# A change to a kernel

A Trainium2 kernel in Tile for eight cores. Each change is traced through the code before it is run; then its result is given, and at the end why.

## The inputs

From the reference program:

~~~python
kernel_name = 'mk_seq_postln_d1_jaxref_r4_9938ad'
~~~

The reference program's inputs, by name, type and shape, before any split over the cores:

~~~text
L0_attn_x: bfloat16 [8, 1024, 256]
L0_attn_w_qkv: bfloat16 [256, 768]
L0_attn_w_out: bfloat16 [256, 256]
L0_ffn_fc1_A: bfloat16 [64, 256, 64]
L0_ffn_fc1_B: bfloat16 [64, 64, 1024]
L0_ffn_fc2_A: bfloat16 [64, 1024, 64]
L0_ffn_fc2_B: bfloat16 [64, 64, 256]
L0_ffn_fc1_logits: bfloat16 [64]
L0_ffn_fc2_logits: bfloat16 [64]
~~~

## The kernel

This version passes the check below.

~~~python
import contextlib
import numpy as np
import ml_dtypes
import concourse.bass as bass
from concourse import mybir
from concourse.libnrt import PhysicalAddress, get_dma_mask_from_physical, logical_to_physical_core_id
F32 = mybir.dt.float32
BF = mybir.dt.bfloat16
U32 = mybir.dt.uint32
ALU = mybir.AluOpType
ACTF = mybir.ActivationFunctionType
AX = mybir.AxisListType
P = 128
NT = 8
D = 256
H = 16
HD = 16
FF = 1024
NR = 8
ALL = ("core_a", "core_b", "hbm")
def input_shard_spec():
    return {
        "L0_attn_x": (ALL, None, None),
        "L0_ffn_fc1_A": (None, "core_a", None),
        "L0_ffn_fc1_B": (None, None, ("core_b", "hbm")),
        "L0_ffn_fc2_A": (None, ALL, None),
    }
C_ID, C_COS, C_SIN, C_IOTA, C_LT, C_RQ, C_I = 0, 128, 256, 384, 512, 576, 577
C_SPLIT = 578
C_CAUSAL, C_BLK = 578, 706
C_END = 842
def _tables():
    scale = float(HD ** (-0.25))
    half = HD // 2
    inv = (1.0 / np.float32(10000.0) ** (np.arange(half, dtype=np.float32) / np.float32(half))).astype(np.float32)
    fr = np.arange(NT * P, dtype=np.float32)[:, None] * inv[None, :]
    cos = np.cos(fr).astype(np.float32) * scale
    sin = np.sin(fr).astype(np.float32) * scale
    bt = np.zeros((P, C_END), np.float32)
    for t in range(NT):
        c, s = cos[t * P:(t + 1) * P], sin[t * P:(t + 1) * P]
        bt[:, C_COS + t * 16:C_COS + t * 16 + 16] = np.concatenate([c, c], 1)
        bt[:, C_SIN + t * 16:C_SIN + t * 16 + 16] = np.concatenate([-s, s], 1)
    bt[:, C_ID:C_ID + P] = np.eye(P)
    j, i = np.meshgrid(np.arange(P), np.arange(P), indexing="ij")
    bt[:, C_CAUSAL:C_CAUSAL + P] = (i >= j)
    for h in range(8):
        bt[h * 16:(h + 1) * 16, C_BLK + h * 17:C_BLK + (h + 1) * 17] = 1.0
    ii = np.arange(P)
    bt[:, C_IOTA:C_IOTA + P] = (ii % 32)[None, :]
    bt[:, C_LT:C_LT + 64] = (np.arange(64)[None, :] < ii[:, None])
    bt[:, C_RQ] = ii // 32
    bt[:, C_I] = ii
    return bt.astype(ml_dtypes.bfloat16)
def send(nc, cc, arm, sem, every, mine, out, t0, n):
    lg = arm.logical
    r = lg % NR
    phys = [logical_to_physical_core_id(lg - r + k, arm.node_id_4, trn_type="TRN2") for k in range(NR)]
    masks = [get_dma_mask_from_physical(p, phys[0]) for p in phys]
    dst = PhysicalAddress.from_phys(phys[0])
    cols = slice(t0 * D, (t0 + n) * D)
    if r:
        cc.remote_dma(every[:, r - 1, cols], mine[:, t0:t0 + n, :].rearrange("p t d -> p (t d)"), remote_sem=sem,
                      pid=dst.pnc, routing_id=dst.rid, dma_engine_mask=masks[r])
    else:
        cc.wait_entry_barrier(synchronizes=[])
        cc.wait_inc(sem, sum(m.bit_count() for m in masks[1:]), acquire=[every[:, :, cols]])
        for t in range(t0, t0 + n):
            nc.sync.dma_start(out=out[1:NR, t * P:(t + 1) * P, :].rearrange("r p d -> p r d"),
                              in_=every[:, :, t * D:(t + 1) * D])
def kernel(tc, ins, outs):
    nc = tc.nc
    x_d, wqkv_d, wout_d = ins["L0_attn_x"], ins["L0_attn_w_qkv"], ins["L0_attn_w_out"]
    a1_d, b1_d = ins["L0_ffn_fc1_A"], ins["L0_ffn_fc1_B"]
    a2_d, b2_d = ins["L0_ffn_fc2_A"], ins["L0_ffn_fc2_B"]
    lg = [ins["L0_ffn_fc1_logits"], ins["L0_ffn_fc2_logits"]]
    out = outs[0]
    bt_d = nc.inline_tensor(_tables(), name="ktab_bf")
    ENG = mybir.EngineType
    CH = [list(range(NR))]
    with (
        tc.sbuf_pool(name="pers", bufs=1) as pp,
        tc.sbuf_pool(name="work", bufs=3) as wp,
        tc.psum_pool(name="ps", bufs=1) as ps,
        contextlib.ExitStack() as es,
    ):
        es.enter_context(tc.manual_schedule(engines={ENG.PE, ENG.Activation, ENG.DVE, ENG.Pool}))
        def S(shape, dt=F32, name="s_ps"):
            return ps.tile(shape, dt, name=name, tag="S", bufs=4)
        def O(shape, dt=F32, name="o_ps"):
            return ps.tile(shape, dt, name=name, tag="O", bufs=3)
        tmp = {}
        lrow = pp.tile([64, 2, 64], BF, name="lrow")
        cst = pp.tile([P, 3], F32, name="cst")
        ones = pp.tile([64, P], F32, name="ones")
        bt = pp.tile([P, C_END], BF, name="bt")
        x_sb = pp.tile([P, NT, D], BF, name="x_sb")
        wqkv = pp.tile([P, 2, 768], BF, name="wqkv")
        wout = pp.tile([P, 2, D], BF, name="wout")
        xv = x_d[0].rearrange("(t p) d -> p t d", p=P)
        nc.sync.dma_start(out=x_sb[:, 0:2], in_=xv[:, 0:2])
        nc.scalar.dma_start(out=bt[:, 0:C_SPLIT], in_=bt_d[:, 0:C_SPLIT])
        nc.sync.dma_start(out=wqkv[:], in_=wqkv_d.rearrange("(a p) n -> p a n", p=P))
        for s in range(2):
            nc.gpsimd.dma_start(out=lrow[:, s, :], in_=lg[s].rearrange("(o k) -> o k", o=1).to_broadcast([64, 64]))
        nc.sync.dma_start(out=x_sb[:, 2:4], in_=xv[:, 2:4])
        nc.scalar.dma_start(out=bt[:, C_SPLIT:C_END], in_=bt_d[:, C_SPLIT:C_END])
        nc.sync.dma_start(out=x_sb[:, 4:8], in_=xv[:, 4:8])
        nc.sync.dma_start(out=wout[:], in_=wout_d.rearrange("(a p) n -> p a n", p=P))
        ident = bt[:, C_ID:C_ID + P]
        causal = bt[:, C_CAUSAL:C_CAUSAL + P]
        every = pp.tile([P, NR - 1, NT * D], BF, name="every")
        vaug = pp.tile([P, NT, H, 17], BF, name="vaug")
        qx = [pp.tile([P, 2, D], BF, name=f"qx{i}") for i in range(3)]
        nc.gpsimd.memset(cst[:, 2:3], -0.5)
        nc.gpsimd.memset(ones[:], 1.0)
        nc.gpsimd.memset(vaug[:, :, :, 16:17], 1.0)
        for q in qx:
            nc.gpsimd.memset(q[:], 0.0)
        xT = pp.tile([P, 2, NT, P], BF, name="xT")
        qT = pp.tile([P, 2, 2, NT, P], BF, name="qT")
        kT = pp.tile([P, 2, NT, P], BF, name="kT")
        ktok = pp.tile([P, NT, D], BF, name="ktok")
        def xtr(t, tag, eng):
            xt_ps = tag([P, 2, P], BF, name="xt_ps")
            for a in range(2):
                nc.tensor.transpose(xt_ps[:, a, :], x_sb[:, t, a * P:(a + 1) * P], ident)
            eng(out=xT[:, :, t, :], in_=xt_ps[:])
        lcol = pp.tile([64, 2], F32, name="lcol")
        nmax = pp.tile([64, 2], F32, name="nmax")
        gt = pp.tile([64, 2], F32, name="gt")
        eq = pp.tile([64, 2], F32, name="eq")
        rank = pp.tile([64, 2], F32, name="rank")
        ee = pp.tile([64, 2, 2], F32, name="ee")
        esel = pp.tile([64, 2], F32, name="esel")
        junk = pp.tile([64, 6, 64], F32, name="junk")
        perm = pp.tile([64, 2, P], F32, name="perm")
        permb = pp.tile([64, 2, P], BF, name="permb")
        idx = [(pp.tile([32, 1], U32, name=f"idxa{s}"), pp.tile([P, 1], U32, name=f"idxb{s}")) for s in range(2)]
        wsel = [pp.tile([P, 1], F32, name=f"w{s}") for s in range(2)]
        def topk_a():
            nc.vector.tensor_copy(out=cst[:, 0:2], in_=bt[:, C_RQ:C_RQ + 2])
            for s in range(2):
                nc.vector.scalar_tensor_tensor(out=junk[:, s], in0=lrow[:, s, :], scalar=1.0, in1=ident[0:64, 0:64],
                                               op0=ALU.mult, op1=ALU.mult, accum_out=lcol[:, s:s + 1])
            nc.vector.tensor_reduce(out=nmax[:], in_=lrow[:], axis=AX.X, op=ALU.max, negate=True)
            for s in range(2):
                nc.vector.tensor_scalar(out=junk[:, 4 + s], in0=lrow[:, s, :], scalar1=lcol[:, s:s + 1], scalar2=None,
                                        op0=ALU.is_gt, op1=ALU.add, accum_out=gt[:, s:s + 1])
                nc.vector.scalar_tensor_tensor(out=junk[:, 2 + s], in0=lrow[:, s, :], scalar=lcol[:, s:s + 1],
                                               in1=bt[0:64, C_LT:C_LT + 64], op0=ALU.is_equal, op1=ALU.mult,
                                               accum_out=eq[:, s:s + 1])
            nc.vector.tensor_tensor(out=rank[:], in0=gt[:], in1=eq[:], op=ALU.add)
            for s in range(2):
                nc.vector.tensor_scalar(out=permb[:, s, :], in0=bt[0:64, C_IOTA:C_IOTA + P], scalar1=rank[:, s:s + 1],
                                        scalar2=None, op0=ALU.is_equal)
                nc.scalar.activation(out=ee[:, s, 1:2], in_=lcol[:, s:s + 1], func=ACTF.Exp, bias=nmax[:, s:s + 1])
        def topk_b():
            pi = O([P, 2], name="pi")
            for s in range(2):
                nc.tensor.matmul(pi[:, s:s + 1], lhsT=permb[:, s, :], rhs=bt[0:64, C_I:C_I + 1], start=True, stop=True)
            for s in range(2):
                nc.vector.tensor_copy(out=idx[s][0][:], in_=pi[0:32, s:s + 1])
                nc.vector.tensor_scalar(out=idx[s][1][:], in0=pi[:, s:s + 1], scalar1=4.0, scalar2=cst[:, 0:1],
                                        op0=ALU.mult, op1=ALU.add)
        def topk_c():
            for s in range(2):
                nc.scalar.copy(out=perm[:, s, :], in_=permb[:, s, :])
                nc.vector.scalar_tensor_tensor(out=esel[:, s:s + 1], in0=rank[:, s:s + 1], scalar=31.5,
                                               in1=ee[:, s, 1:2], op0=ALU.is_lt, op1=ALU.mult)
            pw = O([P, 4], name="pw")
            for s in range(2):
                nc.tensor.matmul(pw[:, 2 * s:2 * s + 1], lhsT=perm[:, s, :], rhs=ee[:, s, 1:2], start=True, stop=True)
                nc.tensor.matmul(pw[:, 2 * s + 1:2 * s + 2], lhsT=ones[:], rhs=esel[:, s:s + 1], start=True, stop=True)
            tmp["pw"] = pw
        def topk_d():
            pw = tmp.pop("pw")
            for s in range(2):
                rs = pp.tile([P, 1], F32, name=f"rs{s}")
                nc.vector.reciprocal(out=rs[:], in_=pw[:, 2 * s + 1:2 * s + 2])
                nc.vector.tensor_tensor(out=wsel[s][:], in0=pw[:, 2 * s:2 * s + 1], in1=rs[:], op=ALU.mult)
        abig, bbig = [], []
        RUN = 8192 - 48
        def gathers():
            for s, (ad, bd) in enumerate(((a1_d, b1_d), (a2_d, b2_d))):
                idxa, idxb = idx[s]
                ab = pp.tile([P, 8192], BF, name=f"ab{s}")
                bb = pp.tile([P, 16, 256], BF, name=f"bb{s}")
                for rq in range(4):
                    nc.gpsimd.indirect_dma_start(
                        out=ab[32 * rq:32 * rq + 32, 0:RUN], out_offset=None,
                        in_=ad.rearrange("k d r -> k (d r)"),
                        in_offset=bass.IndirectOffsetOnAxis(ap=idxa[:, 0:1], axis=0),
                        element_offset=rq * 16)
                nc.gpsimd.indirect_dma_start(
                    out=bb[:].rearrange("p a b -> p (a b)"), out_offset=None,
                    in_=bd.rearrange("k (q r) f -> (k q) (r f)", q=4),
                    in_offset=bass.IndirectOffsetOnAxis(ap=idxb[:, 0:1], axis=0))
                abig.append(ab)
                bbig.append(bb)
        def qkv(t):
            qk_ps = S([P, 512], name="qk_ps")
            v_ps = O([P, 256], name="v_ps")
            for a in range(2):
                nc.tensor.matmul(qk_ps[:], lhsT=xT[:, a, t, :], rhs=wqkv[:, a, 0:512], start=(a == 0), stop=(a == 1))
            for a in range(2):
                nc.tensor.matmul(v_ps[:], lhsT=xT[:, a, t, :], rhs=wqkv[:, a, 512:768], start=(a == 0), stop=(a == 1))
            tmp["qkv", t] = (qk_ps, v_ps)
        def evac(t):
            qk_ps, v_ps = tmp.pop(("qkv", t))
            qk = wp.tile([P, 512], BF, name="qk")
            nc.scalar.copy(out=qk[:], in_=qk_ps[:])
            nc.scalar.copy(out=vaug[:, t, :, 0:16], in_=v_ps[:].rearrange("p (h e) -> p h e", h=H))
            tmp["qk", t] = qk
        def rope(t, pool_add):
            qk = tmp.pop(("qk", t))
            ta = wp.tile([P, 512], BF, name="ta")
            tb = wp.tile([P, 512], BF, name="tb")
            cosv = bt[:, C_COS + t * 16:C_COS + t * 16 + 16].unsqueeze(1).to_broadcast([P, 32, 16])
            nc.vector.tensor_tensor(out=ta[:].rearrange("p (h e) -> p h e", e=16),
                                    in0=qk[:].rearrange("p (h e) -> p h e", e=16), in1=cosv, op=ALU.mult)
            qk4 = qk[:].rearrange("p (h u e) -> p h u e", u=2, e=8)
            tb4 = tb[:].rearrange("p (h u e) -> p h u e", u=2, e=8)
            for u in range(2):
                sv = bt[:, C_SIN + t * 16 + u * 8:C_SIN + t * 16 + u * 8 + 8].unsqueeze(1).to_broadcast([P, 32, 8])
                nc.vector.tensor_tensor(out=tb4[:, :, u, :], in0=qk4[:, :, 1 - u, :], in1=sv, op=ALU.mult)
            tt = wp.tile([P, 512], BF, name="tt")
            (nc.gpsimd if pool_add else nc.vector).tensor_tensor(out=tt[:], in0=ta[:], in1=tb[:], op=ALU.add)
            tmp["tt", t] = tt
        def expo(t):
            tt = tmp["tt", t]
            te = wp.tile([P, 512], BF, name="te")
            nc.scalar.activation(out=te[:], in_=tt[:], func=ACTF.Exp)
            tmp["te", t] = te
        def elu(t):
            tt, te = tmp.pop(("tt", t)), tmp.pop(("te", t))
            t1 = wp.tile([P, 512], BF, name="t1")
            nc.vector.tensor_scalar(out=t1[:], in0=tt[:], scalar1=1.0, scalar2=None, op0=ALU.add)
            tu = wp.tile([P, 512], BF, name="tu")
            nc.vector.tensor_scalar(out=tu[:], in0=te[:], scalar1=1.0, scalar2=None, op0=ALU.min)
            q = qx[t % 3]
            for o in range(2):
                def ev(ap):
                    return ap.rearrange("p (g o e) -> p g o e", o=2, e=16)[:, :, o, :]
                nc.vector.tensor_tensor(out=ev(q[:, o, :]), in0=ev(t1[:, 0:256]), in1=ev(tu[:, 0:256]), op=ALU.max)
            nc.vector.tensor_tensor(out=ktok[:, t, :], in0=t1[:, 256:512], in1=tu[:, 256:512], op=ALU.max)
        def qktr(t):
            q = qx[t % 3]
            tr = S([P, 6, P], BF, name="tr_ps")
            for a in range(2):
                for o in range(2):
                    nc.tensor.transpose(tr[:, a * 2 + o, :], q[:, o, a * P:(a + 1) * P], ident)
                nc.tensor.transpose(tr[:, 4 + a, :], ktok[:, t, a * P:(a + 1) * P], ident)
            tmp["tr", t] = tr
        def trevac(t):
            tr = tmp.pop(("tr", t))
            nc.vector.tensor_copy(out=qT[:, :, :, t, :].rearrange("p a o k -> p (a o) k"), in_=tr[:, 0:4, :])
            nc.scalar.copy(out=kT[:, :, t, :], in_=tr[:, 4:6, :])
        def ok(t):
            return 0 <= t < NT
        def a1_period(t, mid=None):
            if ok(t + 4):
                xtr(t + 4, O, nc.scalar.copy)
            if ok(t + 2):
                qkv(t + 2)
            if ok(t + 1):
                evac(t + 1)
            if ok(t):
                rope(t, t >= 4)
                expo(t)
            if mid:
                mid()
            if ok(t - 1):
                elu(t - 1)
                qktr(t - 1)
            if ok(t - 2):
                trevac(t - 2)
        x1 = pp.tile([P, NT, D], BF, name="x1")
        eps_nh = cst[:, 2:3]
        def ln_stats(key, src_ps):
            st6 = wp.tile([P, 6], F32, name="st6")
            mv = wp.tile([P, 2], F32, name="mv")
            nc.vector.bn_stats(out=st6[:], in_=src_ps)
            nc.vector.bn_aggr(out=mv[:], in_=st6[:])
            tmp[key] = mv
        def ln_rstd(key, neg):
            mv = tmp[key]
            ve = wp.tile([P, 1], F32, name="ve")
            rstd = wp.tile([P, 1], F32, name="rstd")
            nc.gpsimd.tensor_scalar(out=ve[:], in0=mv[:, 1:2], scalar1=1e-5, scalar2=None, op0=ALU.add)
            nc.gpsimd.tensor_tensor(out=rstd[:], in0=ve[:], in1=eps_nh, op=ALU.pow)
            nmr = None
            if neg:
                nmr = wp.tile([P, 1], F32, name="nmr")
                nc.gpsimd.tensor_scalar(out=nmr[:], in0=mv[:, 0:1], scalar1=rstd[:], scalar2=-1.0, op0=ALU.mult,
                                        op1=ALU.mult)
            tmp[key] = (mv, rstd, nmr)
        def scores(t):
            sc = [S([P, 2, 2, P], name="sc") for _ in range(4)]
            for a in range(2):
                for g in range(4):
                    r = slice(32 * g, 32 * g + 32)
                    nc.tensor.matmul(sc[g][:, a, :, :], lhsT=kT[r, a, t, :], rhs=qT[r, a, :, t, :],
                                     start=(a == 0), stop=(a == 1), skip_group_check=True)
            tmp["sc", t] = sc
        def masks_dve(t, g):
            sc, sT = tmp["sc", t], tmp["sT", t]
            nc.vector.tensor_tensor(
                out=sT[:, g].rearrange("p a o k -> p (a o) k"), in0=sc[g][:].rearrange("p a o k -> p (a o) k"),
                in1=causal.unsqueeze(1).to_broadcast([P, 4, P]), op=ALU.mult)
        def masks_pool(t):
            sc = tmp["sc", t]
            sT = wp.tile([P, 4, 2, 2, P], BF, name="sT")
            for g in (2, 3):
                sr = wp.tile([P, 4, P], BF, name="sr")
                nc.scalar.copy(out=sr[:], in_=sc[g][:].rearrange("p a o k -> p (a o) k"))
                nc.gpsimd.affine_select(out=sT[:, g].rearrange("p a o k -> p (a o) k"), in_=sr[:],
                                        pattern=[[0, 4], [1, P]], compare_op=ALU.is_ge, fill=0.0, base=0,
                                        channel_multiplier=-1)
            tmp["sT", t] = sT
        def state(t):
            if t == 0:
                tmp["st_ps"] = ps.tile([P, 2, 136], F32, name="st_ps", tag="ST", bufs=1)
            for a in range(2):
                nc.tensor.matmul(tmp["st_ps"][:, a, :], lhsT=ktok[:, t, a * P:(a + 1) * P],
                                 rhs=vaug[:, t, a * 8:(a + 1) * 8, :],
                                 start=(t == 0 and a == 0), stop=True, skip_group_check=True)
        def stmask(t):
            st = wp.tile([P, 2, 136], BF, name="st")
            nc.vector.tensor_tensor(out=st[:], in0=tmp["st_ps"][:],
                                    in1=bt[:, C_BLK:C_BLK + 136].unsqueeze(1).to_broadcast([P, 2, 136]), op=ALU.mult)
            tmp["st", t] = st
        def inter(t):
            ot = O([P, 512], name="o_ps")
            tmp["ot", t] = ot
            tmp["o", t] = o_ps = ot[:, 0:272].rearrange("p (h e) -> p h e", e=17)
            if t == 0:
                return
            st = tmp.pop(("st", t))
            for a in range(2):
                for o in range(2):
                    nc.tensor.matmul(ot[:, a * 136:(a + 1) * 136], lhsT=qT[:, a, o, t, :], rhs=st[:, a, :],
                                     start=(a == 0 and o == 0), stop=False, skip_group_check=True)
        def pv(t):
            o_ps = tmp["o", t]
            first = t == 0
            sT = tmp.pop(("sT", t))
            for g in (0, 1, 2, 3):
                for a in range(2):
                    for o in range(2):
                        h = a * 8 + 2 * g + o
                        last = (g == 3 and a == 1 and o == 1)
                        nc.tensor.matmul(o_ps[:, h, :], lhsT=sT[:, g, a, o, :], rhs=vaug[:, t, h, :],
                                         start=first, stop=last, skip_group_check=True)
                        first = False
        def den(t):
            dn = wp.tile([P, H], F32, name="dn")
            nc.vector.tensor_scalar(out=dn[:], in0=tmp["o", t][:, :, 16], scalar1=1e-6, scalar2=None, op0=ALU.max)
            tmp["dn", t] = dn
        def rec(t):
            rc = wp.tile([P, H], F32, name="rc")
            nc.vector.reciprocal(out=rc[:], in_=tmp.pop(("dn", t))[:])
            tmp["rc", t] = rc
        def obm(t):
            o_ps = tmp.pop(("o", t))
            ob = wp.tile([P, D], BF, name="ob")
            nc.vector.tensor_tensor(out=ob[:].rearrange("p (h e) -> p h e", e=16), in0=o_ps[:, :, 0:16],
                                    in1=tmp.pop(("rc", t))[:].unsqueeze(2).to_broadcast([P, H, 16]), op=ALU.mult)
            tmp["ob", t] = ob
        def bnst(key, src_ps):
            st6 = wp.tile([P, 6], F32, name="st6")
            nc.vector.bn_stats(out=st6[:], in_=src_ps)
            tmp[key] = st6
        def bnag(key):
            mv = wp.tile([P, 2], F32, name="mv")
            nc.vector.bn_aggr(out=mv[:], in_=tmp[key][:])
            tmp[key] = mv
        def otr(t):
            ob = tmp.pop(("ob", t))
            ot = tmp["ot", t][:, 288:416].bitcast(BF).rearrange("p (a k) -> p a k", a=2)
            for a in range(2):
                nc.tensor.transpose(ot[:, a, :], ob[:, a * P:(a + 1) * P], ident)
            oT = wp.tile([P, 2, P], BF, name="oT")
            nc.scalar.copy(out=oT[:], in_=ot)
            tmp["oT", t] = oT
        def wo(t):
            oT = tmp.pop(("oT", t))
            y = tmp.pop(("ot", t))[:, 0:256]
            for a in range(2):
                nc.tensor.matmul(y, lhsT=oT[:, a, :], rhs=wout[:, a, :], start=(a == 0), stop=False,
                                 skip_group_check=True)
            for a in range(2):
                nc.tensor.matmul(y[:, a * P:(a + 1) * P], lhsT=xT[:, a, t, :], rhs=ident, start=False,
                                 stop=(a == 1), skip_group_check=True)
            tmp["y", t] = y
        def x1norm(t):
            mv, rstd, nmr = tmp.pop(("mva", t))
            y = tmp.pop(("y", t))
            nc.scalar.activation(out=x1[:, t, :], in_=y, func=ACTF.Identity, bias=nmr[:], scale=rstd[:])
        def a2_period(t, mid=None, dve=None, pe=None):
            if ok(t):
                masks_pool(t)
                masks_dve(t, 0)
                masks_dve(t, 1)
            if ok(t - 3):
                x1norm(t - 3)
            if ok(t + 1):
                scores(t + 1)
            if mid:
                mid()
            if ok(t) and t < NT - 1:
                state(t)
            if ok(t - 1):
                den(t - 1)
            if ok(t - 2):
                bnst(("mva", t - 2), tmp["y", t - 2])
            if ok(t - 1):
                rec(t - 1)
            if ok(t - 2):
                bnag(("mva", t - 2))
                ln_rstd(("mva", t - 2), True)
            if ok(t - 1):
                obm(t - 1)
            if ok(t + 1) and t >= 0:
                stmask(t + 1)
            if dve:
                dve()
            if pe:
                pe()
            if ok(t - 1):
                otr(t - 1)
            if ok(t):
                inter(t)
                pv(t)
            if ok(t - 1):
                wo(t - 1)
        wmine = pp.tile([P, 512], BF, name="wmine")
        wall = pp.tile([P, NR, 512], BF, name="wall")
        asc = [pp.tile([P, P, 16], BF, name=f"asc{s}") for s in range(2)]
        def ascale(s):
            nc.vector.tensor_scalar(out=asc[s][:], in0=abig[s][:].rearrange("p (d r) -> p d r", r=64)[:, :, 0:16],
                                    scalar1=wsel[s][:], scalar2=None, op0=ALU.mult)
        def compose(s, r0, r1):
            if r0 == 0:
                tmp["w_ps"] = O([P, 256], name="w_ps")
            w_ps = tmp["w_ps"]
            for r in range(r0, r1):
                nc.tensor.matmul(w_ps[:], lhsT=asc[s][:, :, r], rhs=bbig[s][:, r, :], start=(r == 0), stop=(r == 15))
            if r1 == 16:
                nc.scalar.copy(out=wmine[:, s * 256:(s + 1) * 256], in_=w_ps[:])
        def wgather():
            with tc.collective(replica_groups=CH, shared_outs=[wall[:]], sems=1) as cc:
                (recv,) = cc.sems
                inc = cc.remote_dma_broadcast_einops(wall[:], wmine[:], remote_sem=recv, repeat="R p f -> S p R f")
                cc.wait_inc(recv, inc, acquire=[wall[:]])
        mine = pp.tile([P, NT, D], BF, name="mine")
        def x1tr(t):
            x1t_ps = ps.tile([P, 2, P], BF, name="x1t_ps", tag="ST", bufs=1)
            for a in range(2):
                nc.tensor.transpose(x1t_ps[:, a, :], x1[:, t, a * P:(a + 1) * P], ident)
            x1T = wp.tile([P, 2, P], BF, name="x1T")
            nc.vector.tensor_copy(out=x1T[:], in_=x1t_ps[:])
            tmp["x1T", t] = x1T
        def ffn1(t):
            x1T = tmp["x1T", t]
            hT = wp.tile([P, 8, P], BF, name="hT")
            for hf in range(2):
                h_ps = S([P, 4, P], name="h_ps")
                for j in range(4):
                    ft_i = hf * 4 + j
                    for a in range(2):
                        c0 = (ft_i % 2) * P
                        nc.tensor.matmul(h_ps[:, j, :], lhsT=wall[:, a * 4 + ft_i // 2, c0:c0 + P], rhs=x1T[:, a, :],
                                         start=(j == 0 and a == 0), stop=(a == 1), skip_group_check=True)
                nc.scalar.activation(out=hT[:, hf * 4:(hf + 1) * 4, :], in_=h_ps[:], func=ACTF.Gelu_apprx_tanh)
            tmp["hT", t] = hT
        def ffn2(t):
            x1T, hT = tmp.pop(("x1T", t)), tmp.pop(("hT", t))
            y_ps = O([P, D], name="y2_ps")
            for f in range(8):
                nc.tensor.matmul(y_ps[:], lhsT=hT[:, f, :], rhs=wall[:, f, 256:512], start=(f == 0), stop=(f == 7))
            tmp["y2", t] = y_ps
        def fnorm(t):
            y_ps = tmp.pop(("y2", t))
            yr = wp.tile([P, D], F32, name="yr")
            nc.vector.tensor_tensor(out=yr[:], in0=y_ps[:], in1=x1[:, t, :], op=ALU.add)
            bnst(("mvf", t), yr[:])
            bnag(("mvf", t))
            ln_rstd(("mvf", t), False)
            mv, rstd, _ = tmp.pop(("mvf", t))
            nc.vector.tensor_scalar(out=mine[:, t, :], in0=yr[:], scalar1=mv[:, 0:1], scalar2=rstd[:],
                                    op0=ALU.subtract, op1=ALU.mult)
        PIECES = [(0, 2), (2, 2), (4, 2), (6, 1), (7, 1)]
        def send_piece(cc, i):
            t0, n = PIECES[i]
            nc.sync.dma_start(out=out[0, t0 * P:(t0 + n) * P, :].rearrange("(t p) d -> p t d", p=P),
                              in_=mine[:, t0:t0 + n, :])
            for arm in tc.SwitchCoreId([ENG.Pool, ENG.SP], n=256):
                send(nc, cc, arm, cc.sems[i], every, mine, out, t0, n)
        xtr(0, O, nc.vector.tensor_copy)
        xtr(1, O, nc.scalar.copy)
        topk_a()
        qkv(0)
        topk_b()
        gathers()
        qkv(1)
        evac(0)
        xtr(2, O, nc.scalar.copy)
        xtr(3, O, nc.scalar.copy)
        for t in range(0, NT):
            mid = {1: topk_c, 2: topk_d, 6: lambda: ascale(0)}.get(t)
            a1_period(t, mid)
            if t == 7:
                compose(0, 0, 8)
        a2_period(-1)
        a1_period(NT)
        compose(0, 8, 16)
        a2_period(0, mid=lambda: a1_period(NT + 1), dve=lambda: ascale(1))
        a2_period(1, pe=lambda: compose(1, 0, 8))
        a2_period(2, pe=lambda: compose(1, 8, 16))
        a2_period(3)
        wgather()
        a2_period(4)
        a2_period(5)
        a2_period(6)
        a2_period(7)
        cc2 = es.enter_context(tc.collective(replica_groups=CH, shared_outs=[every[:]], sems=len(PIECES)))
        a2_period(8)
        a2_period(9)
        a2_period(10)
        nxt = 0
        for t in range(-2, NT + 2):
            if ok(t + 2):
                x1tr(t + 2)
            if ok(t + 1):
                ffn1(t + 1)
            if ok(t):
                ffn2(t)
            if ok(t - 1):
                fnorm(t - 1)
            if nxt < len(PIECES) and sum(PIECES[nxt]) <= t:
                send_piece(cc2, nxt)
                nxt += 1
~~~

## The check

Each version is built for the chip and then run in the instruction-level simulator with its race detector on. The run must end, and the outputs must be finite and agree with the reference within bounds. A version can fail by a data race, a semaphore race, a deadlock, NaN or inf, wrong values, a read of memory that it has not written, or a refusal by the build. The simulator fills memory that was never written with NaN and refuses most reads of bytes that still belong to an earlier tile. Tile gives a tile its slot at its first write; tiles of one tag take their slots in the order in which the code first writes them, while other ready work may be reordered; a deadlock over slots is found when the kernel is built. The race detector takes semaphore waits and drains, with what follows from them, as order. Queue order serves between TensorE's matmuls and transposes, except in the row-tile case below; on another engine it does not order a compute instruction's write after an earlier compute instruction's read, whatever the distance. It also counts as data races, when nothing orders them, two engines on one PSUM bank and 32-partition quadrant, reads included; two matmuls from different row tiles of one tiling mode into one bank and quadrant; and two Pool instructions in which different Q7 cores both read or both write the same 16 partitions, the cores being counted from each operand's start partition. A wait on an engine's compute instruction covers its earlier compute instructions. Most reads of SBUF or PSUM bytes last written under another tensor's name are refused, padding included.

## Change 1, to the kernel above

~~~diff
--- before.py
+++ after.py
@@ -206,12 +206,13 @@
             for a in range(2):
                 nc.tensor.matmul(v_ps[:], lhsT=xT[:, a, t, :], rhs=wqkv[:, a, 512:768], start=(a == 0), stop=(a == 1))
             tmp["qkv", t] = (qk_ps, v_ps)
-        def evac(t):
-            qk_ps, v_ps = tmp.pop(("qkv", t))
+        def evac_qk(t):
             qk = wp.tile([P, 512], BF, name="qk")
-            nc.scalar.copy(out=qk[:], in_=qk_ps[:])
+            nc.scalar.copy(out=qk[:], in_=tmp["qkv", t][0][:])
+            tmp["qk", t] = qk
+        def evac_v(t):
+            v_ps = tmp.pop(("qkv", t))[1]
             nc.scalar.copy(out=vaug[:, t, :, 0:16], in_=v_ps[:].rearrange("p (h e) -> p h e", h=H))
-            tmp["qk", t] = qk
         def rope(t, pool_add):
             qk = tmp.pop(("qk", t))
             ta = wp.tile([P, 512], BF, name="ta")
@@ -259,15 +260,17 @@
         def ok(t):
             return 0 <= t < NT
         def a1_period(t, mid=None):
+            if ok(t + 2):
+                qkv(t + 2)
             if ok(t + 4):
                 xtr(t + 4, O, nc.scalar.copy)
             if ok(t + 2):
-                qkv(t + 2)
-            if ok(t + 1):
-                evac(t + 1)
+                evac_qk(t + 2)
             if ok(t):
                 rope(t, t >= 4)
                 expo(t)
+            if ok(t + 2):
+                evac_v(t + 2)
             if mid:
                 mid()
             if ok(t - 1):
@@ -312,7 +315,7 @@
             sc = tmp["sc", t]
             sT = wp.tile([P, 4, 2, 2, P], BF, name="sT")
             for g in (2, 3):
-                sr = wp.tile([P, 4, P], BF, name="sr")
+                sr = wp.tile([P, 4, P], BF, name="sr", bufs=6)
                 nc.scalar.copy(out=sr[:], in_=sc[g][:].rearrange("p a o k -> p (a o) k"))
                 nc.gpsimd.affine_select(out=sT[:, g].rearrange("p a o k -> p (a o) k"), in_=sr[:],
                                         pattern=[[0, 4], [1, P]], compare_op=ALU.is_ge, fill=0.0, base=0,
@@ -402,37 +405,33 @@
                 masks_pool(t)
                 masks_dve(t, 0)
                 masks_dve(t, 1)
+            if ok(t + 1):
+                scores(t + 1)
             if ok(t - 3):
                 x1norm(t - 3)
-            if ok(t + 1):
-                scores(t + 1)
             if mid:
                 mid()
             if ok(t) and t < NT - 1:
                 state(t)
+            if pe:
+                pe()
+            if ok(t):
+                inter(t)
+                pv(t)
             if ok(t - 1):
                 den(t - 1)
+                rec(t - 1)
+                obm(t - 1)
             if ok(t - 2):
                 bnst(("mva", t - 2), tmp["y", t - 2])
-            if ok(t - 1):
-                rec(t - 1)
-            if ok(t - 2):
                 bnag(("mva", t - 2))
                 ln_rstd(("mva", t - 2), True)
-            if ok(t - 1):
-                obm(t - 1)
             if ok(t + 1) and t >= 0:
                 stmask(t + 1)
             if dve:
                 dve()
-            if pe:
-                pe()
             if ok(t - 1):
                 otr(t - 1)
-            if ok(t):
-                inter(t)
-                pv(t)
-            if ok(t - 1):
                 wo(t - 1)
         wmine = pp.tile([P, 512], BF, name="wmine")
         wall = pp.tile([P, NR, 512], BF, name="wall")
@@ -441,13 +440,17 @@
             nc.vector.tensor_scalar(out=asc[s][:], in0=abig[s][:].rearrange("p (d r) -> p d r", r=64)[:, :, 0:16],
                                     scalar1=wsel[s][:], scalar2=None, op0=ALU.mult)
         def compose(s, r0, r1):
+            w_ps = O([P, 256], name="w_ps")
+            for r in range(r0, r1):
+                nc.tensor.matmul(w_ps[:], lhsT=asc[s][:, :, r], rhs=bbig[s][:, r, :], start=(r == r0),
+                                 stop=(r == r1 - 1))
             if r0 == 0:
-                tmp["w_ps"] = O([P, 256], name="w_ps")
-            w_ps = tmp["w_ps"]
-            for r in range(r0, r1):
-                nc.tensor.matmul(w_ps[:], lhsT=asc[s][:, :, r], rhs=bbig[s][:, r, :], start=(r == 0), stop=(r == 15))
-            if r1 == 16:
-                nc.scalar.copy(out=wmine[:, s * 256:(s + 1) * 256], in_=w_ps[:])
+                wh = wp.tile([P, 256], F32, name="wh")
+                nc.scalar.copy(out=wh[:], in_=w_ps[:])
+                tmp["wh"] = wh
+            else:
+                nc.vector.tensor_tensor(out=wmine[:, s * 256:(s + 1) * 256], in0=w_ps[:], in1=tmp.pop("wh")[:],
+                                        op=ALU.add)
         def wgather():
             with tc.collective(replica_groups=CH, shared_outs=[wall[:]], sems=1) as cc:
                 (recv,) = cc.sems
@@ -503,24 +506,24 @@
         qkv(0)
         topk_b()
         gathers()
+        evac_qk(0)
         qkv(1)
-        evac(0)
         xtr(2, O, nc.scalar.copy)
+        evac_v(0)
+        evac_qk(1)
+        evac_v(1)
         xtr(3, O, nc.scalar.copy)
         for t in range(0, NT):
-            mid = {1: topk_c, 2: topk_d, 6: lambda: ascale(0)}.get(t)
+            mid = {1: topk_c, 2: topk_d}.get(t)
             a1_period(t, mid)
-            if t == 7:
-                compose(0, 0, 8)
         a2_period(-1)
         a1_period(NT)
-        compose(0, 8, 16)
-        a2_period(0, mid=lambda: a1_period(NT + 1), dve=lambda: ascale(1))
-        a2_period(1, pe=lambda: compose(1, 0, 8))
-        a2_period(2, pe=lambda: compose(1, 8, 16))
-        a2_period(3)
+        a2_period(0, mid=lambda: a1_period(NT + 1), dve=lambda: ascale(0))
+        a2_period(1, pe=lambda: compose(0, 0, 8))
+        a2_period(2, pe=lambda: compose(0, 8, 16), dve=lambda: ascale(1))
+        a2_period(3, pe=lambda: compose(1, 0, 8))
+        a2_period(4, pe=lambda: compose(1, 8, 16))
         wgather()
-        a2_period(4)
         a2_period(5)
         a2_period(6)
         a2_period(7)
~~~

### Trace

1. Hunks in order.
   - `evac` splits into `evac_qk` (S bank to `qk`) and `evac_v` (O bank to `vaug`).
   - `a1_period` puts `qkv(t + 2)` before `xtr(t + 4)` and evacuates tile t+2 instead of t+1; this touches tags `qk`, S and O.
   - `sr` goes from 3 to 6 slots.
   - `a2_period` moves `scores` before `x1norm`, and `pe`, `inter` and `pv` before `den`, `rec` and `obm`; `wo` follows `otr` directly.
   - `compose` uses one O tile per half, a new SBUF tile `wh` (F32) and a DVE add into `wmine`.
   - The driver reorders the prologue, moves both `ascale` calls and all `compose` calls, and puts `wgather` after period 4.

2. Names. `evac_qk` reads `tmp["qkv", t][0]` without a pop, and `evac_v` pops it afterwards. Calls cover t=0 and 1 in the prologue and t+2 = 2..7 in periods 0..5. `rope(t)` pops `("qk", t)`, which was set two periods earlier. No call of the old `evac` remains. Each of the eight tiles is evacuated exactly once.

3. Tag `qk`, 3 slots. Does `evac_qk(t + 2)` before `rope(t)` need a fourth? The prologue makes qk0 and qk1. Period 0 makes qk2 before `rope(0)`, so three are live. Period 1 makes qk3, which needs qk0's slot; its readers are in `rope(0)` on DVE, in period 0. Period 5 makes qk7 while qk5 and qk6 are live, and qk4 was read in period 4. ACT waits only on the previous period's rope, and that rope needs an older `qk`. Exactly three slots suffice.

4. O slots in the prologue. xt0, xt1 and v0 fill three. `pi` takes the slot freed by xt0's DVE copy, and v1 takes xt1's. Then `xtr(2)` needs a slot while v0 and v1 are both unread, since `evac_v(0)` and `evac_v(1)` come later on ACT. Can that close a cycle? `pi` is released by the DVE reads in `topk_b`, which depend on nothing later. A strict rotation would instead give xt2 v0's slot and hang.

5. Is rotation excluded? In the old code the O order was xt0, xt1, v0, pi, v1, xt2, xt3, xt4. Rotation would give xt4 (index 7) the slot of v1 (index 4), whose `evac(1)` stood behind the copy of `xtr(4)` on ACT, and that would hang a version that passes. So slots come from whichever is free, and xt2 takes `pi`'s slot. The prologue proceeds.

6. O slots in the loop. Period 1: v3 and xt5 are taken and both are evacuated before `topk_c` takes `pw`. Period 2: `pw` is still live, and v4 and xt6 use the other two; `topk_d` then frees `pw`. Period 5: only v7. Never more than three.

7. S slots around the change of phase. `scores(0)` in `a2_period(-1)` needs four banks while tr6 holds one. `trevac(6)` runs on DVE and ACT in `a1_period(8)`, behind `elu(7)`, which needs only `expo(7)`; its PE source `qktr(6)` precedes `scores(0)`. Next, tr7 waits for one of the sc0 readers, the mask operations of period 0. `scores(1)` takes the remaining three as the masks free them, plus tr7's bank, released by `trevac(7)` in `mid`. DVE reaches that after `masks_dve(0, 0)` and `(0, 1)`, and ACT after the two `sr` copies; neither waits on `scores(1)`. No cycle.

8. O slots in the attention phase. In period t=4, `x1norm(1)` frees ot1; ot2 and ot3 are live. `compose(1, 8, 16)` takes the third slot, and the DVE add inside the same call frees it. DVE reaches that add behind only the masks of period 4, whose inputs precede it. Then `inter(4)` takes the slot. In period 3 the `wh` copy on ACT stands behind `x1norm(0)`, which needs `nmr` from period 2. In period 7 the live tiles are ot5 and ot6, ot4 being freed by `x1norm(4)`. So `x1norm` moving after `scores` is harmless: PE's `scores` needs only the masks.

9. Does `inter(t)` now run before something it needs? `st(t)` comes from `stmask(t)` in period t-1, and sT(t) from masks at the head of period t. At t=0 it returns early. `den(t - 1)` reads ot(t-1), written by `pv(t - 1)` one period back. `otr(t - 1)` still follows `obm(t - 1)`, and `wo` needs `oT`, so ACT's read of columns 288:416 precedes PE's write to that bank. `bnst(t - 2)` on DVE and the later `x1norm` on ACT read one bank, but `nmr` chains them through `bnag` and Pool. The semaphores follow from these data dependencies.

10. ST bank. `state(t)` is written before `stmask(t + 1)` in period t, and `state(t + 1)` comes a period later, held by the DVE read. The Trainium skill's PSUM page allows a synchronised read of a partial sum in the middle of a group, and that is the use here.

11. `compose` numerics. Each half has `start=(r == r0)`: 0 for the first, 8 for the second, in a bank of its own (256 F32 is 1 KiB, padded to a bank). The first matmul therefore clears the bits, as the PSUM page asks. `wh` holds r=0..7 in F32, and the add gives the whole sum, rounded once to BF. The add has one PSUM and one SBUF input, so the page's limit of one PSUM tensor input holds. `tmp["wh"]` is set at `r0 == 0` and popped at `r0 == 8`, alternating over the four calls.

12. Order of `asc` and `wmine`. `ascale(0)` is in period 0 and its composes in periods 1 and 2. `ascale(1)` is at DVE's end of period 2 and its composes in periods 3 and 4. `abig` and `wsel` are filled in the prologue and period 2 of the a1 loop. `wgather` follows period 4, so both halves of `wmine` are written by then, and `wall` is first read in `ffn1`. `cc2` still opens after `wgather` has closed.

13. SBUF space. Growth is 3 × 1024 for `sr` and 3 × 1024 for `wh`, 6144 bytes. Persistent tiles come to about 145.5 thousand bytes (`ab` 32768, `every` 28672, `bb` 16384, the rest). Work tiles come to 3 × about 17.7 thousand, or 53.2 thousand. With growth the total is near 204.8 thousand, about 200 KiB, against roughly 208 KiB usable on the SBUF page. About 8 KiB is left.

14. Pool. `affine_select` keeps its operands starting at partition 0, so each core keeps its own 16 partitions; more `sr` slots only loosen ACT. DVE and Pool write different g of `sT`. The row tiles of `scores` still go to four separate banks.

15. Weighing. No fault was met. The riskiest new access is the first write of xt2 while v0 and v1 wait; it is closed by the `topk_b` reads that release `pi`. Next is the `w_ps` slot before `inter(t)`, closed by the evacuation inside `compose`. The version is expected to build, finish and agree with the reference.

Verdict before the run: it passes the check (chance of passing: 88 in 100).

### Result

The version passed the check.

## Why change 1 passed

A near version deadlocked:

~~~text
concourse.bass_interp.DeadlockException: Deadlock detected!
Tile o_ps_679 (needed by I-680, InstMatmult from kernel.py::345) is waiting for a slot of tag 'O' of pool 'ps' (bufs=3); all of that tag's slots are held by o_ps_567, o_ps_610, w_ps_637.
If the tiles on a line above must be live at the same time, raise bufs= for their tag or give some of them another tag.
Core 0, ins I-681, InstMatmult from kernel.py::345 deadlocked waiting for instruction I-680, InstMatmult from kernel.py::345 to start in instruction I-681
Core 0, ins I-682, InstMatmult from kernel.py::345 deadlocked waiting for instruction I-681, InstMatmult from kernel.py::345 to start in instruction I-682
[cut]
~~~

From that version to this one:

~~~diff
--- before.py
+++ after.py
@@ -414,4 +414,6 @@
             if ok(t) and t < NT - 1:
                 state(t)
+            if pe:
+                pe()
             if ok(t):
                 inter(t)
@@ -421,6 +423,4 @@
                 rec(t - 1)
                 obm(t - 1)
-            if pe:
-                pe()
             if ok(t - 2):
                 bnst(("mva", t - 2), tmp["y", t - 2])
@@ -441,11 +441,15 @@
                                     scalar1=wsel[s][:], scalar2=None, op0=ALU.mult)
         def compose(s, r0, r1):
+            w_ps = O([P, 256], name="w_ps")
+            for r in range(r0, r1):
+                nc.tensor.matmul(w_ps[:], lhsT=asc[s][:, :, r], rhs=bbig[s][:, r, :], start=(r == r0),
+                                 stop=(r == r1 - 1))
             if r0 == 0:
-                tmp["w_ps"] = O([P, 256], name="w_ps")
-            w_ps = tmp["w_ps"]
-            for r in range(r0, r1):
-                nc.tensor.matmul(w_ps[:], lhsT=asc[s][:, :, r], rhs=bbig[s][:, r, :], start=(r == 0), stop=(r == 15))
-            if r1 == 16:
-                nc.scalar.copy(out=wmine[:, s * 256:(s + 1) * 256], in_=w_ps[:])
+                wh = wp.tile([P, 256], F32, name="wh")
+                nc.scalar.copy(out=wh[:], in_=w_ps[:])
+                tmp["wh"] = wh
+            else:
+                nc.vector.tensor_tensor(out=wmine[:, s * 256:(s + 1) * 256], in0=w_ps[:], in1=tmp.pop("wh")[:],
+                                        op=ALU.add)
         def wgather():
             with tc.collective(replica_groups=CH, shared_outs=[wall[:]], sems=1) as cc:
~~~

The tightest place is tag O, `bufs=3`. An attention tile `ot` is taken in `inter(t)` and released only by `x1norm(t)`, three periods later. In period 2, ot0 and ot1 are therefore still held when `inter(2)` asks for a slot, so one slot is left for it and `w_ps` together.

The near version held one `w_ps` from `compose(0, 0, 8)` in period 1 to `compose(0, 8, 16)` in period 2, with `pe()` after `inter(t)` and `pv(t)`. The message fits: `o_ps_679` waits while `o_ps_567`, `o_ps_610` and `w_ps_637` hold the slots, likely ot2 against ot0, ot1 and the half-finished sum. The matmuls that complete `w_ps`, for which the ACT copy that releases it waits, stood behind `inter(2)` on TensorE.

In the version that passes, `pe()` stands before `inter(t)`, and each half takes its own `w_ps` and evacuates it inside the call, into `wh` or by the add into `wmine`. That read depends on nothing from `inter(2)`, so ot2 gets the slot. The passing kernel before the change also held `w_ps` over two periods, but its `pe()` came before `inter(t)`.

The split of `compose` alone, with `pe()` after `inter(t)` as in the near version, would likely still block (not run). The rule, that a tile keeps its slot until its last reader, comes from the code and the message.

On a chip. No chip run of this version is shown, and a pass in the simulator leaves that open.

The trace in hindsight. The forecast was right. Step 8 decided it: `w_ps` is evacuated inside the call before `inter(4)` takes the slot. It worked through periods 3, 4 and 7, not period 2, where the near version likely stopped; the same argument holds there, with ot0 and ot1 held. Recounted: persistent tiles near 145.5 thousand bytes, work tiles near 53.2 thousand, growth 6144. Step 5 inferred free-slot allocation from the earlier version passing; that was an inference, not a printed rule, and the pass agrees with it. The result also settles the S and `qk` slot doubts of steps 3 and 7.

To carry over. When work that borrows a PSUM slot is moved among pipeline stages sharing its tag, count the tiles live at each first write and check that the release does not stand behind that same write on an in-order queue.
